# A change to a kernel

A Trainium2 kernel in Tile for eight cores. Each change is traced through the code before it is run; then its result is given, and at the end why.

## The inputs

From the reference program:

~~~python
kernel_name = 'mk_recurrent_d2_jaxref_r8_4d415b'
~~~

The reference program's inputs, by name, type and shape, before any split over the cores:

~~~text
L0_attn_x: bfloat16 [4, 512, 128]
L0_attn_global_token: bfloat16 [1, 1, 128]
L0_attn_qkv_w: bfloat16 [384, 128]
L0_attn_proj_w: bfloat16 [128, 128]
L0_attn_proj_b: bfloat16 [128]
L0_ffn_router_weight: bfloat16 [8, 128]
L0_ffn_router_bias: bfloat16 [8]
L0_ffn_gate_up_proj: bfloat16 [8, 128, 512]
L0_ffn_gate_up_bias: bfloat16 [8, 512]
L0_ffn_down_proj: bfloat16 [8, 256, 128]
L0_ffn_down_bias: bfloat16 [8, 128]
L1_attn_w_qkv: bfloat16 [3072, 128]
L1_attn_w_out: bfloat16 [128, 1024]
L1_attn_rel_bias: bfloat16 [255, 16]
L1_ffn_router_W: bfloat16 [128, 15]
L1_ffn_router_b: bfloat16 [15]
L1_ffn_sW1: bfloat16 [128, 128]
L1_ffn_sb1: bfloat16 [128]
L1_ffn_sW2: bfloat16 [128, 128]
L1_ffn_sb2: bfloat16 [128]
L1_ffn_eW1: bfloat16 [15, 128, 128]
L1_ffn_eb1: bfloat16 [15, 128]
L1_ffn_eW2: bfloat16 [15, 128, 128]
L1_ffn_eb2: bfloat16 [15, 128]
~~~

## The kernel

This version passes the check below. Parts that the changes do not touch are left out, as marked.

~~~python
import numpy as np
import ml_dtypes
from concourse import bass, mybir
F32 = mybir.dt.float32
F16 = mybir.dt.float16
BF16 = mybir.dt.bfloat16
AF = mybir.ActivationFunctionType
ALU = mybir.AluOpType
AX = mybir.AxisListType
MASK = -30000.0
GROUPS = [list(range(8))]
SILU7 = float(7.0 * 1.702 / (1.0 + np.exp(-7.0 * 1.702)))
def input_shard_spec():
    return {"L0_attn_x": (("core_a", "core_b"), None, None)}
def _consts():
    c = {}
    c["i16"] = np.eye(128, dtype=np.float16)
    j = np.zeros((128, 128), np.float16)
    for r in range(64):
        j[r, 63 - r] = 1.0
        j[64 + r, 64 + 63 - r] = 1.0
    bm = np.zeros((128, 16), np.float16)
# ... lines 23 to 29 left out
    bmpad = np.zeros((128, 4, 16), np.float16)
# ... lines 31 to 61 left out
    c["sel"] = sel.astype(ml_dtypes.bfloat16)
    return c
def kernel(tc, ins, outs):
    nc = tc.nc
    out = outs[0]
    C = {k: nc.inline_tensor(v, name="kc_" + k) for k, v in _consts().items()}
    pid = nc.partition_id()
    par = pid % 2
    bat = pid // 2
    import contextlib
    ctx = contextlib.ExitStack()
    with ctx:
        W = ctx.enter_context(tc.tile_pool(name="w", bufs=1))
        A = ctx.enter_context(tc.tile_pool(name="a", bufs=1))
        T = ctx.enter_context(tc.tile_pool(name="t", bufs=3))
        PB = ctx.enter_context(tc.tile_pool(name="pb", bufs=3, space=bass.MemoryType.PSUM))
        PM = ctx.enter_context(tc.tile_pool(name="pm", bufs=2, space=bass.MemoryType.PSUM))
        def pbig(dt=F32):
            return PB.tile([128, 1024], dt, name="big", tag="big")
        def pmm(shape=(128, 512), dt=F32):
            return PM.tile(list(shape), dt, name="mm", tag="mm")
        def th(a):
            return a.tensor if hasattr(a, "tensor") else a
        mm = nc.tensor.matmul
        V = nc.vector
        x = ins["L0_attn_x"]
        xn_t = A.tile([128, 4, 128], BF16, name="x_nat")
# ... lines 89 to 91 left out
        def load(name, shape, src, eng=nc.sync, dt=BF16):
            t = W.tile(shape, dt, name=name)
            eng.dma_start(out=t[:], in_=src)
            return t
        i16 = load("i16", [128, 128], C["i16"][:, :], nc.sync, F16)
        wqkv0 = load("wqkv0", [128, 3, 128], ins["L0_attn_qkv_w"].rearrange("(w o) c -> o w c", w=3))
        kaq = W.tile([128, 770], F16, name="kaq")
# ... lines 99 to 102 left out
        gT = load("gT", [128, 1], ins["L0_attn_global_token"].rearrange("a b c -> c (a b)"), nc.scalar)
        rw0 = load("rw0", [8, 128], ins["L0_ffn_router_weight"][:, :], nc.scalar)
        rb0 = load("rb0", [128, 8], bass.AP(th(ins["L0_ffn_router_bias"]), 0, [[0, 128], [1, 8]]), nc.scalar)
        pk = load("pk", [128, 848], C["pk"][:, :], nc.sync, F16)
        ksel = pk[:, 0:128]
        bm128 = pk[:, 128:144]
        bmpad = pk[:, 144:208].rearrange("p (g m) -> p g m", g=4)
# ... lines 110 to 113 left out
        pw0 = load("pw0", [128, 128], ins["L0_attn_proj_w"][:, :], nc.scalar)
        gup = W.tile([128, 8, 512], BF16, name="gup")
        gsrc = ins["L0_ffn_gate_up_proj"].rearrange("e h n -> h e n")
        nc.sync.dma_start(out=gup[:, 0:4, 256:512], in_=gsrc[:, 0:4, 256:512])
        gbt = th(ins["L0_ffn_gate_up_bias"])
        gub = W.tile([128, 8, 256], BF16, name="gub")
        nc.gpsimd.memset(gub[:], 0.0)
        nc.gpsimd.memset(gub[0:2, :, :], 1.0)
        nc.sync.dma_start(out=gub[0:1, :, :], in_=bass.AP(gbt, 256, [[4096, 1], [512, 8], [1, 256]]))
        nc.sync.dma_start(out=gup[:, 4:8, 256:512], in_=gsrc[:, 4:8, 256:512])
        ggb = load("ggb", [16, 128], bass.AP(gbt, 0, [[512, 8], [128, 2], [1, 128]]))
        rbias = load("rbias", [128, 2, 16], bass.AP(th(ins["L1_attn_rel_bias"]), 0, [[16, 128], [127 * 16, 2], [1, 16]]))
        nc.sync.dma_start(out=gup[:, 0:4, 0:256], in_=gsrc[:, 0:4, 0:256])
        nc.sync.dma_start(out=gup[:, 4:8, 0:256], in_=gsrc[:, 4:8, 0:256])
        dwn = W.tile([128, 8, 2, 128], BF16, name="dwn")
# ... lines 129 to 131 left out
        dwb = load("dwb", [8, 128], ins["L0_ffn_down_bias"][:, :])
        pb0 = load("pb0", [128, 128], bass.AP(th(ins["L0_attn_proj_b"]), 0, [[0, 128], [1, 128]]))
        w1s = ins["L1_attn_w_qkv"].rearrange("(d w h) c -> d w h c", w=3, h=16)
        w1 = load("w1qk", [64, 2, 16, 128], w1s[:, 0:2, :, :])
        w1v = load("w1v", [64, 16, 128], w1s[:, 2, :, :])
        wo1 = load("wo1", [128, 1024], ins["L1_attn_w_out"][:, :])
        ew1 = W.tile([128, 16, 128], BF16, name="ew1")
# ... lines 139 to 142 left out
        eb1 = W.tile([16, 128], BF16, name="eb1")
        nc.sync.dma_start(out=eb1[0:15, :], in_=ins["L1_ffn_eb1"][:, :])
        nc.sync.dma_start(out=eb1[15:16, :], in_=ins["L1_ffn_sb1"].rearrange("(a h) -> a h", a=1))
        ew2 = W.tile([128, 16, 128], BF16, name="ew2")
        nc.sync.dma_start(out=ew2[:, 0:15, :], in_=ins["L1_ffn_eW2"].rearrange("e d h -> d e h"))
        nc.sync.dma_start(out=ew2[:, 15, :], in_=ins["L1_ffn_sW2"][:, :])
        eb2 = W.tile([16, 128], BF16, name="eb2")
        nc.sync.dma_start(out=eb2[0:15, :], in_=ins["L1_ffn_eb2"][:, :])
        nc.sync.dma_start(out=eb2[15:16, :], in_=ins["L1_ffn_sb2"].rearrange("(a h) -> a h", a=1))
        mhalf = W.tile([128, 4], F32, name="mhalf")
        V.memset(mhalf[:], -0.5)
        ones16 = W.tile([128, 512], F16, name="ones16")
        V.memset(ones16[:], 1.0)
        warm = pmm()
        for _ in range(10):
            mm(warm[:], lhsT=ones16[:, 0:128], rhs=ones16[:], start=True, stop=True)
        wpad = W.tile([128, 2, 16, 32], BF16, name="wpad")
        V.memset(wpad[:], 0.0)
        ibf = W.tile([128, 128], BF16, name="ibf")
        V.tensor_copy(ibf[:], i16[:])
        i32 = W.tile([128, 128], F32, name="i32")
        V.tensor_copy(i32[:], i16[:])
        def lnorm(src, k, dst, nm):
            st = T.tile([128, k, 6], F32, name=nm + "st")
            mv = T.tile([128, k, 2], F32, name=nm + "mv")
            ve = T.tile([128, k], F32, name=nm + "ve")
            rs = T.tile([128, k], F32, name=nm + "rs")
            for i in range(k):
                V.bn_stats(st[:, i, :], src[:, i, :])
                V.bn_aggr(mv[:, i, :], st[:, i, :])
            V.tensor_scalar(ve[:], mv[:, :, 1], 1e-5, None, ALU.add)
            nc.gpsimd.tensor_tensor(rs[:], ve[:], mhalf[:, 0:k], ALU.pow)
            for i in range(k):
                V.tensor_scalar(dst[:, i, :], src[:, i, :], mv[:, i, 0:1], rs[:, i : i + 1], ALU.subtract, ALU.mult)
        xn32 = A.tile([128, 4, 128], F32, name="xn32")
        lnorm(xn_t, 4, xn32, "l0")
        wp = pmm((128, 1024), BF16)
        for w in range(3):
            nc.tensor.transpose(wp[:, 128 * w : 128 * w + 128], wqkv0[:, w, :], ibf[:])
        nc.tensor.transpose(wp[:, 384:512], pw0[:], ibf[:])
        nc.tensor.transpose(wp[:, 512:520], rw0[:], ibf[0:8, 0:8])
        wvk = W.tile([128, 3, 128], BF16, name="wvk")
        nc.scalar.copy(wpad[:, :, :, 0:8], wp[:, 0:256].rearrange("p (w h d) -> p w h d", w=2, h=16))
        nc.scalar.copy(wvk[:].rearrange("p a b -> p (a b)"), wp[:, 128:512])
        rw0t = W.tile([128, 8], F32, name="rw0t")
        nc.scalar.copy(rw0t[:], wp[:, 512:520])
        kgp = pmm((128, 1))
        mm(kgp[:], lhsT=wvk[:, 0, :], rhs=gT[:], start=True, stop=True)
        kgbd = T.tile([128, 16], F16, name="kgbd")
        V.tensor_scalar(kgbd[:], bm128, kgp[:, 0:1], None, ALU.mult)
        up_ = pmm((128, 16))
        mm(up_[:], lhsT=wqkv0[:, 0, :], rhs=kgbd[:], start=True, stop=True)
        u0 = T.tile([128, 16], F16, name="u0")
        V.tensor_copy(u0[:], up_[:])
        xT = A.tile([128, 513], F16, name="xT")
        xo32 = A.tile([128, 256], F32, name="xo32")
        xo16 = A.tile([128, 257], F16, name="xo16")
# ... lines 200 to 208 left out
        s0p = pmm((16, 257))
        mm(s0p[:], lhsT=u0[:], rhs=xo16[:], start=True, stop=True)
        negm0 = A.tile([128, 257], F16, name="negm0")
        nc.gpsimd.memset(negm0[:], 0.0)
        V.tensor_scalar(negm0[0:16, :], s0p[:], -1.0, 0.0, ALU.mult, ALU.min)
        qT = A.tile([128, 4, 257], F16, name="qT")
        kT = A.tile([128, 4, 513], F16, name="kT")
        def qk(g):
            kp = pbig()
            wk = wpad[:, 1, 4 * g : 4 * g + 4, :].rearrange("p a b -> p (a b)")
            wq = wpad[:, 0, 4 * g : 4 * g + 4, :].rearrange("p a b -> p (a b)")
            mm(kp[:, 0:512], lhsT=wk, rhs=xT[:, 0:512], start=True, stop=False)
            mm(kp[:, 512:513], lhsT=wk, rhs=xT[:, 512:513], start=True, stop=False)
            mm(kp[:, 0:512], lhsT=ksel, rhs=ka[:, 0:512], start=False, stop=True)
            mm(kp[:, 512:513], lhsT=ksel, rhs=ka[:, 512:513], start=False, stop=True)
            nc.scalar.copy(kT[:, g, :], kp[:, 0:513])
            qp = pmm((128, 257))
            mm(qp[:], lhsT=wq, rhs=xo16[:], start=True, stop=False)
            mm(qp[:], lhsT=ksel, rhs=qb, start=False, stop=False)
            mm(qp[:], lhsT=selm[:, g, :], rhs=negm0[:], start=False, stop=True)
            V.tensor_copy(qT[:, g, :], qp[:])
        va = A.tile([128, 4, 16, 32], F16, name="va")
        nc.gpsimd.memset(va[:], 0.0)
        nc.gpsimd.memset(va[:, :, :, 8:9], 1.0)
        vg = A.tile([128, 16, 32], F16, name="vg")
        nc.gpsimd.memset(vg[:], 0.0)
        pg = A.tile([128, 257], BF16, name="pg")
        nc.gpsimd.memset(pg[:], 0.0)
        c0b = W.tile([128, 16, 256], F16, name="c0b")
        for k in range(4):
            nc.gpsimd.memset(c0b[:, 4 * k : 4 * k + 4, :], 0.0)
        e0 = W.tile([128, 128], F16, name="e0")
        nc.gpsimd.memset(e0[:], 0.0)
        nc.gpsimd.memset(e0[0:1, 0:1], 1.0)
        def vproj():
            vp = pmm()
            for i in range(4):
                mm(vp[:, 128 * i : 128 * i + 128], lhsT=xT[:, 128 * i : 128 * i + 128], rhs=wvk[:, 1, :], start=True, stop=True)
            V.tensor_copy(va[:, :, :, 0:8], vp[:].rearrange("p (k h d) -> p k h d", k=4, h=16))
            gb = T.tile([128, 16], BF16, name="gb")
            V.tensor_copy(gb[:], gT[:].to_broadcast([128, 16]))
            vgp = pmm((16, 128))
            mm(vgp[:], lhsT=gb[:], rhs=wvk[:, 1, :], start=True, stop=True)
            V.tensor_copy(vg[0:16, :, :], bv[:])
            V.tensor_tensor(vg[0:16, :, 0:8], vgp[:].rearrange("p (h d) -> p h d", h=16), bv[:, :, 0:8], ALU.mult)
        SC = float(8 ** -0.5)
        lg_ = A.tile([128, 4, 16], F16, name="lg_")
# ... lines 256 to 258 left out
        def scores(g):
            pt = T.tile([128, 4, 643], BF16, name="PT", bufs=2)
            for rnd in range(2):
                sps = [pbig(), pbig()]
                wid = 449 if rnd == 0 else 194
                for kt in (2 * rnd, 2 * rnd + 1):
                    for j in range(4):
                        o = 512 * (j % 2) + koff[kt] - koff[2 * rnd]
                        mm(
                            sps[j // 2][:, o : o + kw[kt]],
                            lhsT=kT[32 * j : 32 * j + 32, g, 128 * kt : 128 * kt + 128],
                            rhs=qT[32 * j : 32 * j + 32, g, kq0[kt] : 257],
                            start=True,
                            stop=True,
                            tile_position=(32 * j, 0),
                        )
                for b in range(2):
                    nc.scalar.activation(
                        pt[:, 2 * b : 2 * b + 2, koff[2 * rnd] : koff[2 * rnd] + wid],
                        sps[b][:].rearrange("p (j c) -> p j c", j=2)[:, :, 0:wid],
                        AF.Exp,
                        scale=SC,
                    )
            return pt
        osb0 = A.tile([128, 4, 257], F32, name="osb0")
        def pv0(g, pt):
            ot = pmm((128, 257))
            mm(ot[:, 1:257], lhsT=vg[:, 4 * g : 4 * g + 4, :].rearrange("p a b -> p (a b)"), rhs=pg[:, 1:257], start=True, stop=False, skip_group_check=True)
            for kt in range(4):
                for j in range(4):
                    mm(
                        ot[32 * j : 32 * j + 32, kq0[kt] : 257],
                        lhsT=va[:, kt, 4 * g + j, :],
                        rhs=pt[:, j, koff[kt] : koff[kt] + kw[kt]],
                        start=False,
                        stop=(kt == 3),
                        skip_group_check=True,
                        tile_position=(0, 32 * j),
                    )
            V.tensor_copy(osb0[:, g, 1:257], ot[:, 1:257])
        def router(lg_ps, rb, E, k, dst, nm):
            lg = T.tile([128, 2, E], F32, name=nm + "lg")
            V.tensor_tensor(lg[:], lg_ps, rb.unsqueeze(1).to_broadcast([128, 2, E]), ALU.add)
            t8 = T.tile([128, 2, 8], F32, name=nm + "t8")
            ng = T.tile([128, 2], F32, name=nm + "ng")
            ex = T.tile([128, 2, E], F32, name=nm + "ex")
            sm = T.tile([128, 2], F32, name=nm + "sm")
            for i in range(2):
                V.max(t8[:, i, :], lg[:, i, :])
            V.tensor_scalar(ng[:], t8[:, :, 0], -1.0, None, ALU.mult)
            for i in range(2):
                nc.scalar.activation(ex[:, i, :], lg[:, i, :], AF.Exp, bias=ng[:, i : i + 1], accum_out=sm[:, i : i + 1])
            rc = T.tile([128, 2], F32, name=nm + "rc")
            V.reciprocal(rc[:], sm[:])
            for i in range(2):
                V.scalar_tensor_tensor(dst[:, i, :], lg[:, i, :], t8[:, i, k - 1 : k], ex[:, i, :], ALU.is_ge, ALU.mult)
                V.tensor_scalar(dst[:, i, :], dst[:, i, :], rc[:, i : i + 1], None, ALU.mult)
        uall = A.tile([128, 8, 512], F16, name="uall")
        acts = A.tile([128, 8, 512], F16, name="acts")
        def ffn_up(e):
            up = pmm()
            for i in range(2):
                mm(up[:, 256 * i : 256 * i + 256], lhsT=gup[:, e, 256 + 128 * i : 384 + 128 * i], rhs=xo16[:, 0:256], start=True, stop=False)
                mm(up[:, 256 * i : 256 * i + 256], lhsT=gub[:, e, 128 * i : 128 * i + 128], rhs=ones16[:, 0:256], start=False, stop=True)
            V.tensor_scalar(uall[:, e, :], up[:], -6.0, 8.0, ALU.max, ALU.min)
        qk(0)
        V.tensor_tensor(lg_[:, 0, :], bmpad[:, 0, :], kT[:, 0, 512:513].to_broadcast([128, 16]), ALU.mult)
        pts = [scores(0)]
        for g in range(1, 4):
            qk(g)
            V.tensor_tensor(lg_[:, g, :], bmpad[:, g, :], kT[:, g, 512:513].to_broadcast([128, 16]), ALU.mult)
# ... lines 330 to 334 left out
        pts.append(scores(1))
        lg0 = pmm((128, 2, 8))
        for i in range(2):
            mm(lg0[:, i, :], lhsT=xo32[:, 128 * i : 128 * i + 128], rhs=rw0t[:], start=True, stop=True)
        cw0 = A.tile([128, 2, 8], F32, name="cw0")
        router(lg0[:], rb0[:], 8, 2, cw0, "r0")
        cwt_ps = pmm((16, 256))
        for i in range(2):
            nc.tensor.transpose(cwt_ps[0:8, 128 * i : 128 * i + 128], cw0[:, i, :], i32[:])
        cwT0 = A.tile([8, 256], F16, name="cwT0")
        V.tensor_copy(cwT0[:], cwt_ps[0:8, :])
        ffn_up(0)
        ffn_up(1)
        pv0(0, pts[0])
        pts.append(scores(2))
        ffn_up(2)
        ffn_up(3)
        pv0(1, pts[1])
        pts.append(scores(3))
        ffn_up(4)
# ... lines 355 to 359 left out
        rbp = pmm((16, 256), BF16)
        nc.tensor.transpose(rbp[:, 0:128], rbias[:, 0, :], ibf[:])
        nc.tensor.transpose(rbp[:, 128:256], rbias[:, 1, :], ibf[:])
        ext = W.tile([16, 768], F16, name="ext")
        nc.gpsimd.memset(ext[:], 0.0)
        rbl = W.tile([16, 1], F32, name="rbl")
# ... lines 366 to 368 left out
        extd = nc.dram_tensor("extd", [16, 768], F16)
        nc.sync.dma_start(out=extd[:, :], in_=ext[:])
        bT = W.tile([128, 16, 256], F16, name="bT")
# ... lines 372 to 377 left out
        gbp = pmm((128, 32), BF16)
        nc.tensor.transpose(gbp[:, 0:16], ggb[:], ibf[0:16, 0:16])
        nc.tensor.transpose(gbp[:, 16:32], eb1[:], ibf[0:16, 0:16])
        gbias = W.tile([128, 16], F32, name="gbias")
        V.tensor_scalar(gbias[:], gbp[:, 0:16], 1.702, None, ALU.mult)
        ebias = W.tile([128, 16], F32, name="ebias")
        V.tensor_copy(ebias[:], gbp[:, 16:32])
        for e in range(0, 8, 2):
            gp = pbig()
            for ee in range(2):
                for i in range(2):
                    mm(gp[:, 512 * ee + 256 * i : 512 * ee + 256 * i + 256], lhsT=gup[:, e + ee, 128 * i : 128 * i + 128], rhs=xo16[:, 0:256], start=True, stop=True)
            z = T.tile([128, 1024], F16, name="z")
            for k in range(4):
                nc.scalar.activation(
                    z[:, 256 * k : 256 * k + 256], gp[:, 256 * k : 256 * k + 256], AF.Silu, scale=1.702, bias=gbias[:, 2 * e + k : 2 * e + k + 1]
                )
# ... lines 395 to 398 left out
        fb = pmm((128, 2, 128))
        for i in range(2):
            mm(fb[:, i, :], lhsT=cwT0[:, 128 * i : 128 * i + 128], rhs=dwb[:], start=True, stop=True)
        facc = A.tile([128, 2, 128], F32, name="facc")
        V.tensor_copy(facc[:], fb[:])
        for e in range(0, 8, 2):
            yp = pbig()
            for ee in range(2):
                for i in range(2):
                    for k in range(2):
                        mm(
                            yp[:, 256 * ee + 128 * i : 256 * ee + 128 * i + 128],
                            lhsT=acts[:, e + ee, 256 * k + 128 * i : 256 * k + 128 * i + 128],
                            rhs=dwn[:, e + ee, k, :],
                            start=(k == 0),
                            stop=(k == 1),
                        )
            for ee in range(2):
                for i in range(2):
                    V.scalar_tensor_tensor(
                        facc[:, i, :], yp[:, 256 * ee + 128 * i : 256 * ee + 128 * i + 128], cw0[:, i, e + ee : e + ee + 1], facc[:, i, :], ALU.mult, ALU.add
                    )
        g0 = A.tile([128, 2, 128], F32, name="g0")
        nc.scalar.activation(g0[:], facc[:], AF.Silu)
# ... lines 423 to 425 left out
        xo = A.tile([128, 2, 128], F32, name="xo")
        V.tensor_copy(xo[:], xop[:])
        V.tensor_copy(osb0[:, :, 0:1], osb0[:, :, 256:257])
        o0 = A.tile([128, 2, 128], F16, name="o0")
        for t in range(2):
# ... lines 431 to 434 left out
            rc0 = T.tile([128, 16, 1], F32, name="rc0")
# ... lines 436 to 440 left out
        o0T = A.tile([128, 256], F16, name="o0T")
        V.tensor_copy(o0T[:], otp[:])
        sp0 = pmm((128, 2, 128))
        for t in range(2):
            mm(sp0[:, t, :], lhsT=o0T[:, 128 * t : 128 * t + 128], rhs=wvk[:, 2, :], start=True, stop=False)
            mm(sp0[:, t, :], lhsT=i16[:], rhs=pb0[:], start=False, stop=True)
        x1 = A.tile([128, 2, 128], F32, name="x1")
        V.tensor_tensor(x1[:], sp0[:], g0[:], ALU.mult)
        V.tensor_tensor(x1[:], x1[:], xo[:], ALU.add)
        w1k = W.tile([64, 16, 128], F16, name="w1k")
        nc.gpsimd.tensor_tensor(w1k[:], w1[:, 1, :, :], w1[:, 1, :, 0:1].to_broadcast([64, 16, 128]), ALU.subtract)
        mh = W.tile([128, 16, 128], F16, name="mh")
        for q in range(2):
# ... lines 454 to 457 left out
            V.tensor_scalar(mh[:, 8 * q : 8 * q + 8, :].rearrange("p a b -> p (a b)"), mp[:], 0.125, None, ALU.mult)
# ... lines 459 to 461 left out
        wvT = W.tile([128, 1024], BF16, name="wvT")
# ... lines 463 to 466 left out
        woT = W.tile([128, 1024], BF16, name="woT")
        nc.scalar.copy(woT[:], wop[:])
        xn1 = A.tile([128, 2, 128], F16, name="xn1")
# ... lines 470 to 473 left out
        x1T = A.tile([128, 256], F16, name="x1T")
        V.tensor_copy(x1T[:], x1tp[:])
        ev1 = A.tile([128, 8, 256], F16, name="ev1")
        with tc.collective(replica_groups=GROUPS, shared_outs=[ev1[:]], sems=1) as cc:
            (recv,) = cc.sems
            cc.remote_dma_broadcast_einops(ev1[:], x1T[:], remote_sem=recv, repeat="R p f -> S p R f")
            cc.wait_inc(recv, 16, acquire=[ev1[:]])
        G = []
        for q in range(4):
            gt = A.tile([128, 4, 256], F16, name=f"G{q}")
# ... lines 484 to 494 left out
        cw1 = A.tile([128, 2, 16], F32, name="cw1")
# ... lines 496 to 500 left out
        cwT1 = A.tile([16, 256], F16, name="cwT1")
        nc.scalar.copy(cwT1[:], cwt1_ps[:])
        hs = A.tile([128, 16, 256], F16, name="hs")
        for e in range(0, 16, 4):
# ... lines 505 to 507 left out
            for k in range(4):
                if k == 3:
                    V.tensor_scalar(hs[:, e + k, :], hp[:, 256 * k : 256 * k + 256], ebias[:, e + k : e + k + 1], 0.0, ALU.add, ALU.max)
                else:
                    nc.scalar.activation(hs[:, e + k, :], hp[:, 256 * k : 256 * k + 256], AF.Relu, bias=ebias[:, e + k : e + k + 1])
        fa1 = A.tile([128, 2, 128], F32, name="fa1")
        fb1 = pmm((128, 2, 128))
        for i in range(2):
            mm(fb1[:, i, :], lhsT=cwT1[:, 128 * i : 128 * i + 128], rhs=eb2[:], start=True, stop=False)
            mm(fb1[:, i, :], lhsT=hs[:, 15, 128 * i : 128 * i + 128], rhs=ew2[:, 15, :], start=False, stop=True)
        V.tensor_copy(fa1[:], fb1[:])
        def ffn1_down(e0_, ne):
            yp = pmm((128, 2, 2, 128))
            for ee in range(ne):
                for i in range(2):
                    mm(yp[:, ee, i, :], lhsT=hs[:, e0_ + ee, 128 * i : 128 * i + 128], rhs=ew2[:, e0_ + ee, :], start=True, stop=True)
            for ee in range(ne):
                for i in range(2):
                    V.scalar_tensor_tensor(fa1[:, i, :], yp[:, ee, i, :], cw1[:, i, e0_ + ee : e0_ + ee + 1], fa1[:, i, :], ALU.mult, ALU.add)
        xf = A.tile([128, 512], F16, name="xf")
        xm = A.tile([128, 512], F16, name="xm")
        for dst in (xm, xf):
            for h in range(2):
                V.tensor_copy(
                    dst[:].rearrange("c (p h u) -> c h p u", p=4, h=2)[:, h : h + 1, :, :],
                    ev1[:, bass.ds(2 * bat + h, 1), :].rearrange("c h (p u) -> c h p u", p=4),
                )
        V.memset(xm[0:1, :], 1.0)
        v1 = A.tile([128, 4, 16, 65], F16, name="v1")
        nc.gpsimd.memset(v1[:, :, :, 64:65], 1.0)
        def pass1(hg):
            nm = T.tile([128, 2, 4], F16, name="nm")
            for hp_ in range(2):
                for t in range(2):
                    sp = pbig()
                    for k in range(2):
                        hl = 2 * hp_ + k
                        h = 4 * hg + hl
                        so = sp[:, 512 * k : 512 * k + 512]
                        mm(so, lhsT=G[hg][:, hl, 128 * t : 128 * t + 128], rhs=xm[:], start=True, stop=True)
                        if t == 0:
                            mm(so[:, 0:256], lhsT=e0[:], rhs=c0b[:, h, :], start=False, stop=True, skip_group_check=True)
                        else:
                            mm(so[:, 0:256], lhsT=j16, rhs=bT[:, h, :], start=False, stop=True, skip_group_check=True)
                    V.tensor_reduce(nm[:, t, 2 * hp_ : 2 * hp_ + 2], sp[:].rearrange("p (k c) -> p k c", k=2), AX.X, ALU.max, negate=True)
            nmp = pmm((4, 256), F16)
            for t in range(2):
                nc.tensor.transpose(nmp[:, 128 * t : 128 * t + 128], nm[:, t, :], i16[:])
            nmT = T.tile([4, 256], F16, name="nmT")
            V.tensor_copy(nmT[:], nmp[:])
            nc.sync.dma_start(out=G[hg][0:1, :, :], in_=nmT[:])
        oT = A.tile([128, 8, 256], F16, name="oT")
        def pass2(hg):
            for hp_ in range(2):
                pts = []
                for k in range(2):
                    hl = 2 * hp_ + k
                    h = 4 * hg + hl
                    sp = pbig()
                    for kt in range(4):
                        so = sp[:, 256 * kt : 256 * kt + 256]
                        mm(so, lhsT=xm[:, 128 * kt : 128 * kt + 128], rhs=G[hg][:, hl, :], start=True, stop=True)
                        if kt < 2:
                            mm(so[:, 128:256], lhsT=bT[:, h, 128 * kt : 128 * kt + 128], rhs=j16, start=False, stop=True, skip_group_check=True)
                            mm(so[:, 0:1], lhsT=c0b[:, h, 128 * kt : 128 * kt + 128], rhs=e0[:, 0:1], start=False, stop=True, skip_group_check=True)
                    pt = T.tile([128, 4, 256], F16, name="pt", bufs=4)
                    nc.scalar.activation(pt[:].rearrange("p a b -> p (a b)"), sp[:], AF.Exp)
                    pts.append(pt)
                ops = pmm((128, 2, 2, 65))
                for t in range(2):
                    for k in range(2):
                        h = 4 * hg + 2 * hp_ + k
                        for kt in range(4):
                            mm(ops[:, t, k, :], lhsT=pts[k][:, kt, 128 * t : 128 * t + 128], rhs=v1[:, kt, h, :], start=(kt == 0), stop=(kt == 3))
                rc = T.tile([128, 4, 1], F32, name="rc1")
                opv = ops[:].rearrange("p t k d -> p (t k) d")
                V.reciprocal(rc[:], opv[:, :, 64:65])
                osb = T.tile([128, 4, 64], F16, name="osb")
                V.tensor_tensor(osb[:], opv[:, :, 0:64], rc[:].to_broadcast([128, 4, 64]), ALU.mult)
                tp = pmm((128, 256), F16)
                for t in range(2):
                    nc.tensor.transpose(tp[:, 128 * t : 128 * t + 128], osb[:, 2 * t : 2 * t + 2, :].rearrange("p a b -> p (a b)"), i16[:])
                V.tensor_copy(oT[:, 2 * hg + hp_, :], tp[:])
# ... lines 591 to 597 left out
        pass2(0)
        pass1(2)
        pass2(1)
        pass1(3)
        pass2(2)
        for e in range(0, 15, 2):
            ffn1_down(e, min(2, 15 - e))
        pass2(3)
        tnh = T.tile([128, 2, 128], F32, name="tnh")
        nc.scalar.activation(tnh[:], fa1[:], AF.Tanh, scale=0.5)
        g1 = A.tile([128, 2, 128], F32, name="g1")
        V.scalar_tensor_tensor(g1[:], tnh[:], 1.0, fa1[:], ALU.add, ALU.mult)
        V.tensor_scalar(g1[:], g1[:], 0.5, None, ALU.mult)
        s1p = pmm((128, 2, 128))
# ... lines 612 to 614 left out
        xo2 = T.tile([128, 2, 128], F32, name="xo2")
        V.tensor_tensor(xo2[:], s1p[:], g1[:], ALU.mult)
        ob = A.tile([128, 256], BF16, name="ob")
        V.tensor_tensor(ob[:].rearrange("p (a b) -> p a b", a=2), xo2[:], x1[:], ALU.add)
        ev2 = A.tile([128, 8, 256], BF16, name="ev2")
# ... lines 620 to 623 left out
        ot = out.tensor if hasattr(out, "tensor") else out
        BS = 512 * 128
        evv = ev2[:].rearrange("p r (t c) -> p t r c", t=2)
        engs = [nc.sync, nc.scalar]
        for p in range(4):
            r0 = 64 * (p % 2)
            for h in range(2):
                u0_ = 1 if p == 0 else 0
                tok = 128 * p + 64 * h - 1 + u0_
                engs[h].dma_start(
# ... lines 634 to 636 left out
        e4 = evv[0:1, 0, :, :].rearrange("p (b h) c -> p b h c", h=2)
        nc.scalar.dma_start(out=bass.AP(ot, 511 * 128, [[128, 1], [BS, 4], [1, 128]]), in_=e4[:, :, 0, :])
        nc.gpsimd.dma_start(out=bass.AP(ot, 63 * 128, [[128, 1], [BS, 4], [1, 128]]), in_=e4[:, :, 1, :])
~~~

## The check

Each version is built for the chip and then run in the instruction-level simulator with its race detector on. The run must end, and the outputs must be finite and agree with the reference within bounds. A version can fail by a data race, a semaphore race, a deadlock, NaN or inf, wrong values, a read of memory that it has not written, or a refusal by the build. The simulator fills memory that was never written with NaN and refuses most reads of bytes that still belong to an earlier tile. Tile gives a tile its slot at its first write; tiles of one tag take their slots in the order in which the code first writes them, while other ready work may be reordered; a deadlock over slots is found when the kernel is built. The race detector takes semaphore waits and drains, with what follows from them, as order. Queue order serves between TensorE's matmuls and transposes, except in the row-tile case below; on another engine it does not order a compute instruction's write after an earlier compute instruction's read, whatever the distance. It also counts as data races, when nothing orders them, two engines on one PSUM bank and 32-partition quadrant, reads included; two matmuls from different row tiles of one tiling mode into one bank and quadrant; and two Pool instructions in which different Q7 cores both read or both write the same 16 partitions, the cores being counted from each operand's start partition. A wait on an engine's compute instruction covers its earlier compute instructions. Most reads of SBUF or PSUM bytes last written under another tensor's name are refused, padding included.

## Change 1, to the kernel above

~~~diff
--- before.py
+++ after.py
@@ -59,6 +59,7 @@
         for u in range(64):
             sel[par, 64 * par + u, u] = 1.0
     c["kaq"] = kaq
+    c["u1"] = np.concatenate([np.zeros((8, 256)), np.ones((8, 256))], axis=1).astype(ml_dtypes.bfloat16)
     c["sel"] = sel.astype(ml_dtypes.bfloat16)
     return c
 def kernel(tc, ins, outs):
@@ -84,6 +85,15 @@
             return a.tensor if hasattr(a, "tensor") else a
         mm = nc.tensor.matmul
         V = nc.vector
+        mhalf = W.tile([128, 4], F32, name="mhalf")
+        V.memset(mhalf[:], -0.5)
+        ones16 = W.tile([128, 256], F16, name="ones16")
+        V.memset(ones16[:], 1.0)
+        dummy = W.tile([128, 1], F32, name="dummy")
+        nc.scalar.activation(dummy[:], mhalf[:, 0:1], AF.Exp)
+        warm = pmm()
+        for _ in range(20):
+            mm(warm[:, 0:256], lhsT=ones16[:, 0:128], rhs=ones16[:], start=True, stop=True)
         x = ins["L0_attn_x"]
         xn_t = A.tile([128, 4, 128], BF16, name="x_nat")
         nc.sync.dma_start(out=xn_t[1:128, :, :], in_=bass.AP(th(x), 0, [[128, 127], [128 * 128, 4], [1, 128]]))
@@ -115,13 +125,12 @@
         gup = W.tile([128, 8, 512], BF16, name="gup")
         gsrc = ins["L0_ffn_gate_up_proj"].rearrange("e h n -> h e n")
         nc.sync.dma_start(out=gup[:, 0:4, 256:512], in_=gsrc[:, 0:4, 256:512])
-        gbt = th(ins["L0_ffn_gate_up_bias"])
-        gub = W.tile([128, 8, 256], BF16, name="gub")
-        nc.gpsimd.memset(gub[:], 0.0)
-        nc.gpsimd.memset(gub[0:2, :, :], 1.0)
-        nc.sync.dma_start(out=gub[0:1, :, :], in_=bass.AP(gbt, 256, [[4096, 1], [512, 8], [1, 256]]))
+        gub = W.tile([128, 8, 512], BF16, name="gub")
+        nc.gpsimd.memset(gub[:, :, 0:256], 0.0)
+        V.memset(gub[:, :, 256:512], 0.0)
+        nc.sync.dma_start(out=gub[0:1, :, :], in_=ins["L0_ffn_gate_up_bias"].rearrange("(a e) n -> a e n", a=1))
+        nc.sync.dma_start(out=gub[1:2, :, :], in_=C["u1"].rearrange("(a e) n -> a e n", a=1))
         nc.sync.dma_start(out=gup[:, 4:8, 256:512], in_=gsrc[:, 4:8, 256:512])
-        ggb = load("ggb", [16, 128], bass.AP(gbt, 0, [[512, 8], [128, 2], [1, 128]]))
         rbias = load("rbias", [128, 2, 16], bass.AP(th(ins["L1_attn_rel_bias"]), 0, [[16, 128], [127 * 16, 2], [1, 16]]))
         nc.sync.dma_start(out=gup[:, 0:4, 0:256], in_=gsrc[:, 0:4, 0:256])
         nc.sync.dma_start(out=gup[:, 4:8, 0:256], in_=gsrc[:, 4:8, 0:256])
@@ -149,13 +158,6 @@
         eb2 = W.tile([16, 128], BF16, name="eb2")
         nc.sync.dma_start(out=eb2[0:15, :], in_=ins["L1_ffn_eb2"][:, :])
         nc.sync.dma_start(out=eb2[15:16, :], in_=ins["L1_ffn_sb2"].rearrange("(a h) -> a h", a=1))
-        mhalf = W.tile([128, 4], F32, name="mhalf")
-        V.memset(mhalf[:], -0.5)
-        ones16 = W.tile([128, 512], F16, name="ones16")
-        V.memset(ones16[:], 1.0)
-        warm = pmm()
-        for _ in range(10):
-            mm(warm[:], lhsT=ones16[:, 0:128], rhs=ones16[:], start=True, stop=True)
         wpad = W.tile([128, 2, 16, 32], BF16, name="wpad")
         V.memset(wpad[:], 0.0)
         ibf = W.tile([128, 128], BF16, name="ibf")
@@ -172,28 +174,24 @@
                 V.bn_aggr(mv[:, i, :], st[:, i, :])
             V.tensor_scalar(ve[:], mv[:, :, 1], 1e-5, None, ALU.add)
             nc.gpsimd.tensor_tensor(rs[:], ve[:], mhalf[:, 0:k], ALU.pow)
+            nb = T.tile([128, k], F32, name=nm + "nb")
+            V.scalar_tensor_tensor(nb[:], mv[:, :, 0], -1.0, rs[:], ALU.mult, ALU.mult)
             for i in range(k):
-                V.tensor_scalar(dst[:, i, :], src[:, i, :], mv[:, i, 0:1], rs[:, i : i + 1], ALU.subtract, ALU.mult)
+                if i % 2 == 0:
+                    V.tensor_scalar(dst[:, i, :], src[:, i, :], mv[:, i, 0:1], rs[:, i : i + 1], ALU.subtract, ALU.mult)
+                else:
+                    nc.scalar.activation(dst[:, i, :], src[:, i, :], AF.Identity, scale=rs[:, i : i + 1], bias=nb[:, i : i + 1])
         xn32 = A.tile([128, 4, 128], F32, name="xn32")
         lnorm(xn_t, 4, xn32, "l0")
         wp = pmm((128, 1024), BF16)
         for w in range(3):
             nc.tensor.transpose(wp[:, 128 * w : 128 * w + 128], wqkv0[:, w, :], ibf[:])
-        nc.tensor.transpose(wp[:, 384:512], pw0[:], ibf[:])
-        nc.tensor.transpose(wp[:, 512:520], rw0[:], ibf[0:8, 0:8])
-        wvk = W.tile([128, 3, 128], BF16, name="wvk")
+        nc.tensor.transpose(wp[:, 384:392], rw0[:], ibf[0:8, 0:8])
+        wvk = W.tile([128, 2, 128], BF16, name="wvk")
         nc.scalar.copy(wpad[:, :, :, 0:8], wp[:, 0:256].rearrange("p (w h d) -> p w h d", w=2, h=16))
-        nc.scalar.copy(wvk[:].rearrange("p a b -> p (a b)"), wp[:, 128:512])
+        nc.scalar.copy(wvk[:].rearrange("p a b -> p (a b)"), wp[:, 128:384])
         rw0t = W.tile([128, 8], F32, name="rw0t")
-        nc.scalar.copy(rw0t[:], wp[:, 512:520])
-        kgp = pmm((128, 1))
-        mm(kgp[:], lhsT=wvk[:, 0, :], rhs=gT[:], start=True, stop=True)
-        kgbd = T.tile([128, 16], F16, name="kgbd")
-        V.tensor_scalar(kgbd[:], bm128, kgp[:, 0:1], None, ALU.mult)
-        up_ = pmm((128, 16))
-        mm(up_[:], lhsT=wqkv0[:, 0, :], rhs=kgbd[:], start=True, stop=True)
-        u0 = T.tile([128, 16], F16, name="u0")
-        V.tensor_copy(u0[:], up_[:])
+        nc.scalar.copy(rw0t[:], wp[:, 384:392])
         xT = A.tile([128, 513], F16, name="xT")
         xo32 = A.tile([128, 256], F32, name="xo32")
         xo16 = A.tile([128, 257], F16, name="xo16")
@@ -206,6 +204,14 @@
         V.tensor_copy(xo32[:].rearrange("c (p h u) -> c p h u", p=4, h=1), xown)
         V.tensor_copy(xo16[:, 0:256], xo32[:])
         V.tensor_copy(xo16[:, 256:257], xo32[:, 0:1])
+        kgp = pmm((128, 1))
+        mm(kgp[:], lhsT=wvk[:, 0, :], rhs=gT[:], start=True, stop=True)
+        kgbd = T.tile([128, 16], F16, name="kgbd")
+        V.tensor_scalar(kgbd[:], bm128, kgp[:, 0:1], None, ALU.mult)
+        up_ = pmm((128, 16))
+        mm(up_[:], lhsT=wqkv0[:, 0, :], rhs=kgbd[:], start=True, stop=True)
+        u0 = T.tile([128, 16], F16, name="u0")
+        V.tensor_copy(u0[:], up_[:])
         s0p = pmm((16, 257))
         mm(s0p[:], lhsT=u0[:], rhs=xo16[:], start=True, stop=True)
         negm0 = A.tile([128, 257], F16, name="negm0")
@@ -221,7 +227,10 @@
             mm(kp[:, 512:513], lhsT=wk, rhs=xT[:, 512:513], start=True, stop=False)
             mm(kp[:, 0:512], lhsT=ksel, rhs=ka[:, 0:512], start=False, stop=True)
             mm(kp[:, 512:513], lhsT=ksel, rhs=ka[:, 512:513], start=False, stop=True)
-            nc.scalar.copy(kT[:, g, :], kp[:, 0:513])
+            if g < 2:
+                nc.scalar.copy(kT[:, g, :], kp[:, 0:513])
+            else:
+                V.tensor_copy(kT[:, g, :], kp[:, 0:513])
             qp = pmm((128, 257))
             mm(qp[:], lhsT=wq, rhs=xo16[:], start=True, stop=False)
             mm(qp[:], lhsT=ksel, rhs=qb, start=False, stop=False)
@@ -257,7 +266,7 @@
         kq0 = [1, 64, 128, 192]
         kw = [256, 193, 129, 65]
         def scores(g):
-            pt = T.tile([128, 4, 643], BF16, name="PT", bufs=2)
+            pt = T.tile([128, 4, 643], BF16, name="PT", bufs=3)
             for rnd in range(2):
                 sps = [pbig(), pbig()]
                 wid = 449 if rnd == 0 else 194
@@ -319,44 +328,58 @@
             up = pmm()
             for i in range(2):
                 mm(up[:, 256 * i : 256 * i + 256], lhsT=gup[:, e, 256 + 128 * i : 384 + 128 * i], rhs=xo16[:, 0:256], start=True, stop=False)
-                mm(up[:, 256 * i : 256 * i + 256], lhsT=gub[:, e, 128 * i : 128 * i + 128], rhs=ones16[:, 0:256], start=False, stop=True)
+                mm(up[:, 256 * i : 256 * i + 256], lhsT=gub[:, e, 256 + 128 * i : 384 + 128 * i], rhs=ones16[:, 0:256], start=False, stop=True)
             V.tensor_scalar(uall[:, e, :], up[:], -6.0, 8.0, ALU.max, ALU.min)
+        def lgk(g):
+            V.tensor_tensor(lg_[:, g, :], bmpad[:, g, :], kT[:, g, 512:513].to_broadcast([128, 16]), ALU.mult)
         qk(0)
-        V.tensor_tensor(lg_[:, 0, :], bmpad[:, 0, :], kT[:, 0, 512:513].to_broadcast([128, 16]), ALU.mult)
+        qk(1)
         pts = [scores(0)]
-        for g in range(1, 4):
-            qk(g)
-            V.tensor_tensor(lg_[:, g, :], bmpad[:, g, :], kT[:, g, 512:513].to_broadcast([128, 16]), ALU.mult)
+        qk(2)
+        lg0 = pmm((128, 2, 8))
+        for i in range(2):
+            mm(lg0[:, i, :], lhsT=xo32[:, 128 * i : 128 * i + 128], rhs=rw0t[:], start=True, stop=True)
+        cw0 = A.tile([128, 2, 8], F32, name="cw0")
+        router(lg0[:], rb0[:], 8, 2, cw0, "r0")
+        pts.append(scores(1))
+        qk(3)
+        cwt_ps = pmm((16, 256))
+        for i in range(2):
+            nc.tensor.transpose(cwt_ps[0:8, 128 * i : 128 * i + 128], cw0[:, i, :], i32[:])
+        cwT0 = A.tile([8, 256], F16, name="cwT0")
+        V.tensor_copy(cwT0[:], cwt_ps[0:8, :])
+        cwd0 = nc.dram_tensor("cwd0", [8, 256], F16)
+        nc.sync.dma_start(out=cwd0[:, :], in_=cwT0[:])
+        cwb0 = A.tile([128, 8, 256], F16, name="cwb0")
+        nc.sync.dma_start(out=cwb0[:], in_=bass.AP(cwd0[:, :].tensor, 0, [[0, 128], [256, 8], [1, 256]]))
+        def ffn_ucw(e):
+            uv = uall[:, e, :].rearrange("p (i n) -> p i n", i=2)
+            nc.gpsimd.tensor_tensor(uv, uv, cwb0[:, e : e + 1, :].to_broadcast([128, 2, 256]), ALU.mult)
+        for g in range(4):
+            lgk(g)
         vproj()
         sgp = pmm((16, 257))
         for g in range(4):
             mm(sgp[:], lhsT=lg_[:, g, :], rhs=qT[:, g, :], start=(g == 0), stop=(g == 3))
         nc.scalar.activation(pg[0:16, 1:257], sgp[:, 1:257], AF.Exp, scale=SC)
-        pts.append(scores(1))
-        lg0 = pmm((128, 2, 8))
-        for i in range(2):
-            mm(lg0[:, i, :], lhsT=xo32[:, 128 * i : 128 * i + 128], rhs=rw0t[:], start=True, stop=True)
-        cw0 = A.tile([128, 2, 8], F32, name="cw0")
-        router(lg0[:], rb0[:], 8, 2, cw0, "r0")
-        cwt_ps = pmm((16, 256))
-        for i in range(2):
-            nc.tensor.transpose(cwt_ps[0:8, 128 * i : 128 * i + 128], cw0[:, i, :], i32[:])
-        cwT0 = A.tile([8, 256], F16, name="cwT0")
-        V.tensor_copy(cwT0[:], cwt_ps[0:8, :])
+        pts.append(scores(2))
         ffn_up(0)
         ffn_up(1)
         pv0(0, pts[0])
-        pts.append(scores(2))
+        pts.append(scores(3))
         ffn_up(2)
         ffn_up(3)
         pv0(1, pts[1])
-        pts.append(scores(3))
+        for e in range(4):
+            ffn_ucw(e)
         ffn_up(4)
         ffn_up(5)
         pv0(2, pts[2])
         ffn_up(6)
         ffn_up(7)
         pv0(3, pts[3])
+        for e in range(4, 8):
+            ffn_ucw(e)
         rbp = pmm((16, 256), BF16)
         nc.tensor.transpose(rbp[:, 0:128], rbias[:, 0, :], ibf[:])
         nc.tensor.transpose(rbp[:, 128:256], rbias[:, 1, :], ibf[:])
@@ -375,51 +398,52 @@
         nc.sync.dma_start(out=c0b[0:1, :, :], in_=bass.AP(et, 448 * par, [[1, 1], [768, 16], [1, 256]]))
         nc.gpsimd.memset(bT[:, :, 0:1], 0.0)
         nc.gpsimd.memset(c0b[0:1, :, 0:1], 0.0)
-        gbp = pmm((128, 32), BF16)
-        nc.tensor.transpose(gbp[:, 0:16], ggb[:], ibf[0:16, 0:16])
-        nc.tensor.transpose(gbp[:, 16:32], eb1[:], ibf[0:16, 0:16])
-        gbias = W.tile([128, 16], F32, name="gbias")
-        V.tensor_scalar(gbias[:], gbp[:, 0:16], 1.702, None, ALU.mult)
+        gbp = pmm((128, 16), BF16)
+        nc.tensor.transpose(gbp[:], eb1[:], ibf[0:16, 0:16])
         ebias = W.tile([128, 16], F32, name="ebias")
-        V.tensor_copy(ebias[:], gbp[:, 16:32])
-        for e in range(0, 8, 2):
+        V.tensor_copy(ebias[:], gbp[:])
+        def gate(e):
             gp = pbig()
             for ee in range(2):
                 for i in range(2):
-                    mm(gp[:, 512 * ee + 256 * i : 512 * ee + 256 * i + 256], lhsT=gup[:, e + ee, 128 * i : 128 * i + 128], rhs=xo16[:, 0:256], start=True, stop=True)
+                    go = gp[:, 512 * ee + 256 * i : 512 * ee + 256 * i + 256]
+                    mm(go, lhsT=gup[:, e + ee, 128 * i : 128 * i + 128], rhs=xo16[:, 0:256], start=True, stop=False)
+                    mm(go, lhsT=gub[:, e + ee, 128 * i : 128 * i + 128], rhs=ones16[:, 0:256], start=False, stop=True)
             z = T.tile([128, 1024], F16, name="z")
-            for k in range(4):
-                nc.scalar.activation(
-                    z[:, 256 * k : 256 * k + 256], gp[:, 256 * k : 256 * k + 256], AF.Silu, scale=1.702, bias=gbias[:, 2 * e + k : 2 * e + k + 1]
-                )
+            nc.scalar.activation(z[:], gp[:], AF.Silu, scale=1.702)
             V.tensor_scalar(z[:], z[:], SILU7, 1.0 / 1.702, ALU.min, ALU.mult)
             V.tensor_tensor(
                 acts[:, e : e + 2, :].rearrange("p a b -> p (a b)"), z[:], uall[:, e : e + 2, :].rearrange("p a b -> p (a b)"), ALU.mult
             )
-        fb = pmm((128, 2, 128))
-        for i in range(2):
-            mm(fb[:, i, :], lhsT=cwT0[:, 128 * i : 128 * i + 128], rhs=dwb[:], start=True, stop=True)
-        facc = A.tile([128, 2, 128], F32, name="facc")
-        V.tensor_copy(facc[:], fb[:])
-        for e in range(0, 8, 2):
-            yp = pbig()
-            for ee in range(2):
-                for i in range(2):
+        def down(e):
+            for i in range(2):
+                for ee in range(2):
                     for k in range(2):
                         mm(
-                            yp[:, 256 * ee + 128 * i : 256 * ee + 128 * i + 128],
+                            facc[:, 128 * i : 128 * i + 128],
                             lhsT=acts[:, e + ee, 256 * k + 128 * i : 256 * k + 128 * i + 128],
                             rhs=dwn[:, e + ee, k, :],
-                            start=(k == 0),
-                            stop=(k == 1),
+                            start=False,
+                            stop=(e + ee == 7 and k == 1),
+                            skip_group_check=True,
                         )
-            for ee in range(2):
-                for i in range(2):
-                    V.scalar_tensor_tensor(
-                        facc[:, i, :], yp[:, 256 * ee + 128 * i : 256 * ee + 128 * i + 128], cw0[:, i, e + ee : e + ee + 1], facc[:, i, :], ALU.mult, ALU.add
-                    )
+        gate(0)
+        gate(2)
+        facc = pbig()
+        for i in range(2):
+            mm(facc[:, 128 * i : 128 * i + 128], lhsT=cwT0[:, 128 * i : 128 * i + 128], rhs=dwb[:], start=True, stop=False, skip_group_check=True)
+        down(0)
+        gate(4)
+        down(2)
+        gate(6)
+        down(4)
+        down(6)
         g0 = A.tile([128, 2, 128], F32, name="g0")
-        nc.scalar.activation(g0[:], facc[:], AF.Silu)
+        nc.scalar.activation(g0[:].rearrange("p a b -> p (a b)"), facc[:, 0:256], AF.Silu)
+        pwt = pmm((128, 128), BF16)
+        nc.tensor.transpose(pwt[:], pw0[:], ibf[:])
+        pwT = W.tile([128, 128], BF16, name="pwT")
+        V.tensor_copy(pwT[:], pwt[:])
         xop = pmm((128, 2, 128))
         for p in range(4):
             mm(xop[64 * (p % 2) : 64 * (p % 2) + 64, p // 2, :], lhsT=sel[:], rhs=xn_t[:, p, :], start=True, stop=True)
@@ -442,20 +466,20 @@
         V.tensor_copy(o0T[:], otp[:])
         sp0 = pmm((128, 2, 128))
         for t in range(2):
-            mm(sp0[:, t, :], lhsT=o0T[:, 128 * t : 128 * t + 128], rhs=wvk[:, 2, :], start=True, stop=False)
+            mm(sp0[:, t, :], lhsT=o0T[:, 128 * t : 128 * t + 128], rhs=pwT[:], start=True, stop=False)
             mm(sp0[:, t, :], lhsT=i16[:], rhs=pb0[:], start=False, stop=True)
         x1 = A.tile([128, 2, 128], F32, name="x1")
         V.tensor_tensor(x1[:], sp0[:], g0[:], ALU.mult)
         V.tensor_tensor(x1[:], x1[:], xo[:], ALU.add)
         w1k = W.tile([64, 16, 128], F16, name="w1k")
-        nc.gpsimd.tensor_tensor(w1k[:], w1[:, 1, :, :], w1[:, 1, :, 0:1].to_broadcast([64, 16, 128]), ALU.subtract)
+        nc.gpsimd.tensor_tensor(w1k[:], w1[:, 1, :, :], w1[:, 1, :, 127:128].to_broadcast([64, 16, 128]), ALU.subtract)
         mh = W.tile([128, 16, 128], F16, name="mh")
         for q in range(2):
             mp = pbig()
             for k in range(8):
                 h = 8 * q + k
                 mm(mp[:, 128 * k : 128 * k + 128], lhsT=w1[:, 0, h, :], rhs=w1k[:, h, :], start=True, stop=True)
-            V.tensor_scalar(mh[:, 8 * q : 8 * q + 8, :].rearrange("p a b -> p (a b)"), mp[:], 0.125, None, ALU.mult)
+            nc.scalar.activation(mh[:, 8 * q : 8 * q + 8, :].rearrange("p a b -> p (a b)"), mp[:], AF.Copy, scale=0.125)
         wvp = pmm((128, 1024), BF16)
         for h in range(16):
             nc.tensor.transpose(wvp[:, 64 * h : 64 * h + 64], w1v[:, h, :], ibf[0:64, 0:64])
@@ -478,6 +502,16 @@
             (recv,) = cc.sems
             cc.remote_dma_broadcast_einops(ev1[:], x1T[:], remote_sem=recv, repeat="R p f -> S p R f")
             cc.wait_inc(recv, 16, acquire=[ev1[:]])
+        xf = A.tile([128, 512], F16, name="xf")
+        xm = A.tile([128, 512], F16, name="xm")
+        nc.gpsimd.memset(xm[96:128, :], 1.0)
+        def spread():
+            for dst, n in ((xm, 127), (xf, 128)):
+                for h in range(2):
+                    V.tensor_copy(
+                        dst[0:n, :].rearrange("c (p h u) -> c h p u", p=4, h=2)[:, h : h + 1, :, :],
+                        ev1[0:n, bass.ds(2 * bat + h, 1), :].rearrange("c h (p u) -> c h p u", p=4),
+                    )
         G = []
         for q in range(4):
             gt = A.tile([128, 4, 256], F16, name=f"G{q}")
@@ -500,39 +534,30 @@
             nc.tensor.transpose(cwt1_ps[:, 128 * i : 128 * i + 128], cw1[:, i, :], i32[:])
         cwT1 = A.tile([16, 256], F16, name="cwT1")
         nc.scalar.copy(cwT1[:], cwt1_ps[:])
+        cwd1 = nc.dram_tensor("cwd1", [16, 256], F16)
+        nc.sync.dma_start(out=cwd1[:, :], in_=cwT1[:])
+        cwb1 = A.tile([128, 15, 256], F16, name="cwb1")
+        nc.sync.dma_start(out=cwb1[:], in_=bass.AP(cwd1[:, :].tensor, 0, [[0, 128], [256, 15], [1, 256]]))
+        spread()
         hs = A.tile([128, 16, 256], F16, name="hs")
-        for e in range(0, 16, 4):
+        def ffn1_up(e):
             hp = pbig()
             for k in range(4):
                 mm(hp[:, 256 * k : 256 * k + 256], lhsT=ew1[:, e + k, :], rhs=x1T[:], start=True, stop=True)
             for k in range(4):
-                if k == 3:
-                    V.tensor_scalar(hs[:, e + k, :], hp[:, 256 * k : 256 * k + 256], ebias[:, e + k : e + k + 1], 0.0, ALU.add, ALU.max)
-                else:
-                    nc.scalar.activation(hs[:, e + k, :], hp[:, 256 * k : 256 * k + 256], AF.Relu, bias=ebias[:, e + k : e + k + 1])
-        fa1 = A.tile([128, 2, 128], F32, name="fa1")
-        fb1 = pmm((128, 2, 128))
-        for i in range(2):
-            mm(fb1[:, i, :], lhsT=cwT1[:, 128 * i : 128 * i + 128], rhs=eb2[:], start=True, stop=False)
-            mm(fb1[:, i, :], lhsT=hs[:, 15, 128 * i : 128 * i + 128], rhs=ew2[:, 15, :], start=False, stop=True)
-        V.tensor_copy(fa1[:], fb1[:])
-        def ffn1_down(e0_, ne):
-            yp = pmm((128, 2, 2, 128))
-            for ee in range(ne):
-                for i in range(2):
-                    mm(yp[:, ee, i, :], lhsT=hs[:, e0_ + ee, 128 * i : 128 * i + 128], rhs=ew2[:, e0_ + ee, :], start=True, stop=True)
-            for ee in range(ne):
-                for i in range(2):
-                    V.scalar_tensor_tensor(fa1[:, i, :], yp[:, ee, i, :], cw1[:, i, e0_ + ee : e0_ + ee + 1], fa1[:, i, :], ALU.mult, ALU.add)
-        xf = A.tile([128, 512], F16, name="xf")
-        xm = A.tile([128, 512], F16, name="xm")
-        for dst in (xm, xf):
-            for h in range(2):
-                V.tensor_copy(
-                    dst[:].rearrange("c (p h u) -> c h p u", p=4, h=2)[:, h : h + 1, :, :],
-                    ev1[:, bass.ds(2 * bat + h, 1), :].rearrange("c h (p u) -> c h p u", p=4),
-                )
-        V.memset(xm[0:1, :], 1.0)
+                nc.scalar.activation(hs[:, e + k, :], hp[:, 256 * k : 256 * k + 256], AF.Relu, bias=ebias[:, e + k : e + k + 1])
+            n = min(4, 15 - e)
+            nc.gpsimd.tensor_tensor(hs[:, e : e + n, :], hs[:, e : e + n, :], cwb1[:, e : e + n, :], ALU.mult)
+        def ffn1_down():
+            fa = pmm((128, 2, 128))
+            for i in range(2):
+                mm(fa[:, i, :], lhsT=cwT1[:, 128 * i : 128 * i + 128], rhs=eb2[:], start=True, stop=False)
+                for e in range(16):
+                    mm(fa[:, i, :], lhsT=hs[:, e, 128 * i : 128 * i + 128], rhs=ew2[:, e, :], start=False, stop=(e == 15))
+            tnh = T.tile([128, 2, 128], F32, name="tnh")
+            nc.scalar.activation(tnh[:], fa[:], AF.Tanh, scale=0.5)
+            V.scalar_tensor_tensor(g1[:], tnh[:], 1.0, fa[:], ALU.add, ALU.mult)
+        g1 = A.tile([128, 2, 128], F32, name="g1")
         v1 = A.tile([128, 4, 16, 65], F16, name="v1")
         nc.gpsimd.memset(v1[:, :, :, 64:65], 1.0)
         def pass1(hg):
@@ -555,7 +580,7 @@
                 nc.tensor.transpose(nmp[:, 128 * t : 128 * t + 128], nm[:, t, :], i16[:])
             nmT = T.tile([4, 256], F16, name="nmT")
             V.tensor_copy(nmT[:], nmp[:])
-            nc.sync.dma_start(out=G[hg][0:1, :, :], in_=nmT[:])
+            nc.sync.dma_start(out=G[hg][127:128, :, :], in_=nmT[:])
         oT = A.tile([128, 8, 256], F16, name="oT")
         def pass2(hg):
             for hp_ in range(2):
@@ -595,25 +620,23 @@
                 mm(vp[:, 512 * k : 512 * k + 512], lhsT=xf[:, 128 * kt : 128 * kt + 128], rhs=wvT[:, 512 * k : 512 * k + 512], start=True, stop=True)
             nc.scalar.copy(v1[:, kt, :, 0:64], vp[:].rearrange("p (h d) -> p h d", h=16))
         pass1(1)
+        ffn1_up(0)
         pass2(0)
+        ffn1_up(4)
         pass1(2)
+        ffn1_up(8)
         pass2(1)
+        ffn1_up(12)
         pass1(3)
         pass2(2)
-        for e in range(0, 15, 2):
-            ffn1_down(e, min(2, 15 - e))
+        ffn1_down()
         pass2(3)
-        tnh = T.tile([128, 2, 128], F32, name="tnh")
-        nc.scalar.activation(tnh[:], fa1[:], AF.Tanh, scale=0.5)
-        g1 = A.tile([128, 2, 128], F32, name="g1")
-        V.scalar_tensor_tensor(g1[:], tnh[:], 1.0, fa1[:], ALU.add, ALU.mult)
-        V.tensor_scalar(g1[:], g1[:], 0.5, None, ALU.mult)
         s1p = pmm((128, 2, 128))
         for t in range(2):
             for k in range(8):
                 mm(s1p[:, t, :], lhsT=oT[:, k, 128 * t : 128 * t + 128], rhs=woT[:, 128 * k : 128 * k + 128], start=(k == 0), stop=(k == 7))
         xo2 = T.tile([128, 2, 128], F32, name="xo2")
-        V.tensor_tensor(xo2[:], s1p[:], g1[:], ALU.mult)
+        V.scalar_tensor_tensor(xo2[:], s1p[:], 0.5, g1[:], ALU.mult, ALU.mult)
         ob = A.tile([128, 256], BF16, name="ob")
         V.tensor_tensor(ob[:].rearrange("p (a b) -> p a b", a=2), xo2[:], x1[:], ALU.add)
         ev2 = A.tile([128, 8, 256], BF16, name="ev2")
@@ -624,16 +647,15 @@
         ot = out.tensor if hasattr(out, "tensor") else out
         BS = 512 * 128
         evv = ev2[:].rearrange("p r (t c) -> p t r c", t=2)
-        engs = [nc.sync, nc.scalar]
+        engs = [nc.sync, nc.scalar, nc.gpsimd]
         for p in range(4):
             r0 = 64 * (p % 2)
             for h in range(2):
-                u0_ = 1 if p == 0 else 0
+                u0_ = 1 if p == 0 and h == 0 else 0
                 tok = 128 * p + 64 * h - 1 + u0_
-                engs[h].dma_start(
+                engs[(2 * p + h) % 3].dma_start(
                     out=bass.AP(ot, tok * 128, [[128, 64 - u0_], [BS, 4], [1, 128]]),
                     in_=evv[r0 + u0_ : r0 + 64, p // 2, :, :].rearrange("p (b h) c -> p b h c", h=2)[:, :, h, :],
                 )
         e4 = evv[0:1, 0, :, :].rearrange("p (b h) c -> p b h c", h=2)
-        nc.scalar.dma_start(out=bass.AP(ot, 511 * 128, [[128, 1], [BS, 4], [1, 128]]), in_=e4[:, :, 0, :])
-        nc.gpsimd.dma_start(out=bass.AP(ot, 63 * 128, [[128, 1], [BS, 4], [1, 128]]), in_=e4[:, :, 1, :])
+        nc.gpsimd.dma_start(out=bass.AP(ot, 511 * 128, [[128, 1], [BS, 4], [1, 128]]), in_=e4[:, :, 0, :])
~~~

### Trace

1. Hunks in order.
- `u1`: new DRAM constant [8,512] bf16, 0 in columns 0-255 and 1 in 256-511.
- `mhalf`, `ones16` (now 256 wide) and `warm` move to the front; `dummy` is new.
- `gub` doubles to 512 columns. Rows 0 and 1 come by DMA; `ggb` goes.
- `lnorm`: odd slices go to ScalarE, with a new `nb`.
- `wvk` has two parts; the proj transpose becomes `pwT`. `kgp` to `u0` move later.
- `qk`: the `kT` copy is split by g. `PT` goes from 2 to 3 buffers.
- The router moves earlier; `cwd0`, `cwb0` and `ffn_ucw` are new.
- `gate`/`down`: `facc` becomes a PSUM tile of tag `big`, accumulated over experts.
- Layer 1: spare row 0 becomes row 127. `cwd1`, `cwb1`, `spread` and `ffn1_up` are new; `ffn1_down` accumulates in PSUM; `g1` loses its halving.
- Output DMAs go round three queues.

2. Bias rows. `gub` gets zeros from two engines on disjoint columns, then row 0 is the bias and row 1 is `u1`. In `gate`, `lhsT=gub[:, e + ee, 128 * i : ...]` times ones gives b; in `ffn_up` the slice from 256 gives b+1. Both match the old sums, since `scale=1.702` now multiplies g+b. Each `go` group starts and stops before the next start in its bank, so the half-bank neighbour is complete.

3. `lnorm`: is `nb` right? It is -mean·rs, and Identity gives rs·x - mean·rs. `mv`, `rs` and `nb` are written before the read, and Tile follows those accesses. The arithmetic agrees.

4. Slots of `PT`. scores(0), (1), (2) take three slots. `pv0(0, pts[0])` precedes `pts.append(scores(3))`, so the fourth first write has a released slot. `big`: gate(0) and gate(2) take two slots and `facc` the third. gate(4) needs gate(0)'s slot, released by its Silu, and gate(6) needs gate(2)'s. There is no cycle.

5. `facc` bits. The seed loop runs i=0: start=True on columns 0-127; i=1: start=True on columns 128-255. Both lie in the first 2 KiB bank of that tile and in all four quadrants. The Trainium skill's PSUM page says a starting matmul clears the written-bits of the whole bank on its quadrants, keeping data. So after i=1, columns 0-127 hold the seed with bits clear.

Then `down(0)`, i=0, ee=0, k=0 has `start=False`. Bits are clear, so it overwrites the seed in columns 0-127; k=1 and later experts add. For i=1 the bits are set and the seed survives. The combined down bias `cwT0`·`dwb` is lost for the first 128 tokens, and `skip_group_check=True` silences the group check. If the kernel runs, `g0`, `x1` and everything downstream are off there by that bias; its size is not visible in the printed lines.

6. Combining weights. `cwb0` broadcasts expert rows from `cwd0` to 128 partitions. `uv` is [128,2,256] times [128,1→2,256], and up columns 256·i + token match. In-place Pool work stays in the same partitions. GpSimd touches only SBUF. The weight is applied once, since `down` no longer multiplies by `cw0`. The layer-1 version covers experts 0-14 with n = 4,4,4,3; expert 15 stays unweighted, as before.

7. Row 127. `w1k` column 127 becomes 0, so `mh` column 127 and, through it, G row 127 are 0 (the G matmul is left out). `xm` row 127 is 1.0 from the memset of 96-127, and the copy covers 0-126. Pass 1 adds 0·1; then `nmT` lands in row 127. Subtracting one channel's column is neutral when the normalised channels sum to zero, the same premise as with row 0. `e0`/`c0b` use partition 0 of another product and do not depend on it.

8. Layer-1 down. Each i finishes its chain of 17 matmuls before the next start, so the fault of step 5 is absent here. Halving moves into `xo2`, once. Output: for p=0, h=1, `tok`=63 now covers what the last gpsimd DMA wrote. No row is left out.

9. Space. Growth is large: `gub` +4096, `PT` +5144, `cwb0` +4096, `cwb1` +7680. Does it fit? The printed tiles are added in bytes per partition.

W: `gup`, `gub`, `w1`, `c0b`, `bT` 5×8192 = 40960; `dwn`, `w1v`, `ew1`, `ew2`, `w1k`, `mh` 6×4096 = 24576; `wo1`, `wpad`, `wvT`, `woT` 4×2048 = 8192; `kaq` 1540, `pk` 1696, `ext` 1536, `wqkv0` 768 = 5540; `ones16`, `i32`, `wvk` 1536; about ten of 256 and small ones, near 2760. W is about 83560.

A: `uall`, `acts`, `hs`, the four G 4×8192 = 32768; `v1` 8320; `cwb1` 7680; `cwb0`, `va`, `oT`, `ev1`, `ev2` 5×4096 = 20480; `kT` 4104, `osb0` 4112, `qT` 2056, `xn32` 2048 = 12320; 1024s (`x_nat`, `xo32`, `vg`, `g0`, `xo`, `x1`, `xf`, `xm`, `g1`) 9216; `xT` 1026; `xo16`, `negm0`, `pg` 1542; 512s (`cwT0`, `o0`, `o0T`, `xn1`, `x1T`, `cwT1`, `ob`) 3584; small 320. A is about 97256.

T: `PT` 3×5144 = 15432; `pt` 4×2048 = 8192; `z` 6144; `nmT` and `osb` 1536 each; `tnh` and `xo2` 3072 each. T is 38984 without its small tiles.

Total 83560 + 97256 + 38984 = 219800, without padding or tiles in left-out lines.

10. The limit. The Trainium skill's SBUF page gives 224 KiB active less 16 KiB of descriptor scratch: 208 KiB = 212992. The total exceeds it by about 6800 bytes. Cross-check on the old code: 219800 - 21016 for the four growths, plus 2048 for the old SBUF `facc` and `fa1`, plus under 1 KiB for `ones16`, `wvk`, `ggb` and `gbias` less the new `pwT`, is about 201700, which fits. Could tiles share? All three pools live in one ExitStack to the end, and without `offset=` only equal tags share slots; these names differ. The sum stands.

11. Weighing. Two faults were found. The space overrun is met at build time on every schedule, before any instruction runs. The cleared seed in `facc` is certain once it runs and would give finite wrong values. The forecast is a refusal for lack of SBUF space; should the builder find room, wrong values from `facc` are next.

Verdict before the run: the build refuses it (chance of passing: 6 in 100).

### Result

The version was refused by the build.

~~~text
ValueError: Not enough space for pool "t" with 42.03125 kb per partition, max_allocated=0 in MemoryType.SB. There was 29.75 kb per partition left
Pool allocated at kernel.py:88
~~~

## Trying a fix

Steps 9 and 10 found this overrun: pool "t" needs 42.03125 kb and 29.75 are left, 12.28125 short. Pairing `hs` with dead `uall`, and `v1` with dead `acts`, frees 16 while keeping the new buffers. Step 5's cleared seed in `facc` needs one start per bank.

~~~diff
--- before.py
+++ after.py
@@ -323,6 +323,6 @@
                 V.scalar_tensor_tensor(dst[:, i, :], lg[:, i, :], t8[:, i, k - 1 : k], ex[:, i, :], ALU.is_ge, ALU.mult)
                 V.tensor_scalar(dst[:, i, :], dst[:, i, :], rc[:, i : i + 1], None, ALU.mult)
-        uall = A.tile([128, 8, 512], F16, name="uall")
-        acts = A.tile([128, 8, 512], F16, name="acts")
+        uall = A.tile([128, 8, 512], F16, name="uall", tag="uall_hs")
+        acts = A.tile([128, 8, 512], F16, name="acts", tag="acts_v1")
         def ffn_up(e):
             up = pmm()
@@ -432,5 +432,5 @@
         facc = pbig()
         for i in range(2):
-            mm(facc[:, 128 * i : 128 * i + 128], lhsT=cwT0[:, 128 * i : 128 * i + 128], rhs=dwb[:], start=True, stop=False, skip_group_check=True)
+            mm(facc[:, 128 * i : 128 * i + 128], lhsT=cwT0[:, 128 * i : 128 * i + 128], rhs=dwb[:], start=(i == 0), stop=False, skip_group_check=True)
         down(0)
         gate(4)
@@ -540,5 +540,5 @@
         nc.sync.dma_start(out=cwb1[:], in_=bass.AP(cwd1[:, :].tensor, 0, [[0, 128], [256, 15], [1, 256]]))
         spread()
-        hs = A.tile([128, 16, 256], F16, name="hs")
+        hs = A.tile([128, 16, 256], F16, name="hs", tag="uall_hs")
         def ffn1_up(e):
             hp = pbig()
@@ -559,5 +559,5 @@
             V.scalar_tensor_tensor(g1[:], tnh[:], 1.0, fa[:], ALU.add, ALU.mult)
         g1 = A.tile([128, 2, 128], F32, name="g1")
-        v1 = A.tile([128, 4, 16, 65], F16, name="v1")
+        v1 = A.tile([128, 4, 16, 65], F16, name="v1", tag="acts_v1")
         nc.gpsimd.memset(v1[:, :, :, 64:65], 1.0)
         def pass1(hg):
~~~

The pairs save 8192 bytes each, so about 45.75 kb meet a need of 42.03125. Layer 0 finishes with `uall` and `acts` before `hs` or `v1` is written, so the slot waits follow the data and no cycle appears. In `facc` the second seed meets clear bits and overwrites, leaving the first seed's bits set. The remaining risk is a fault of the large change that the refusal hid, in a race or in the row-127 rewrite. Chance of passing: 66 in 100.

The patched version passed the check.

The pass confirms that both pairs close the space shortage and that one start over the two seeds gives values within the check's bounds; it was not run on a chip. The patch cures the fault for the check. It gives up some freedom of overlap: `hs` and `v1` wait for the last use of `uall` and `acts`. Pairing `cwb1` with `cwb0` was another source of space, but of 4 kb only, too little by itself. The `facc` hunk was not tested alone.

## Why change 1 failed

Without `offset=`, each distinct tag in an open pool keeps its own slots, `bufs` times its largest tile, whether or not its data is still live; the result of the build bears this out. Before the change there was no `cwb0` or `cwb1`, `gub` was half as wide, and `PT` had two buffers.

The second rule is the bank-wide clearing on the Trainium skill's PSUM page. A later write without a start overwrites where a bit is clear. The old down bias was protected because VectorE copied it from `fb` to SBUF and added the expert sums there, so cleared bits could not lose it.

On a chip. The build refuses this version, so no program exists and nothing reaches a chip.

The trace in hindsight. The forecast of a refusal for lack of SBUF space was right. Steps 9 and 10 decided it and hold. Their excess of about 6800 bytes was a lower bound, as step 9 said: its sum left out the small tiles of `T`, tiles in left-out lines and any padding.

The refusal settles nothing on step 5, since nothing ran. The patched version mends the seed in the same patch and passes, which agrees with step 5 but does not test it apart. The pass also bears out the row 127 rewrite of step 7, within the check's bounds; that step rested partly on the left-out G matmul.

To carry over. When a change adds or widens tiles, such as `cwb0`, `cwb1` and `gub`, or raises a `bufs` count, add up all open SBUF pools in bytes, each tag times its buffers, against the 208 KiB per partition. When a sum moves into PSUM, as `facc` does, check that no second start falls in its bank and quadrants while a seed or partial sum there still waits to be added to.
